# A change to a kernel

A Trainium2 kernel in Tile for eight cores. Each change is traced through the code before it is run; then its result is given, and at the end why.

## The inputs

From the reference program:

~~~python
kernel_name = 'mk_xattn_ffn_d1_seqx_r2_9a55a3'
~~~

The reference program's inputs, by name, type and shape, before any split over the cores:

~~~text
x: bfloat16 [2, 2048, 512]
ctx_1024: bfloat16 [2, 77, 512]
L0_xattn_Wq: bfloat16 [512, 512]
L0_xattn_bq: bfloat16 [512]
L0_xattn_Wk: bfloat16 [512, 512]
L0_xattn_bk: bfloat16 [512]
L0_xattn_Wv: bfloat16 [512, 512]
L0_xattn_bv: bfloat16 [512]
L0_xattn_Wo: bfloat16 [512, 512]
L0_xattn_bo: bfloat16 [512]
L0_ffn_Wg: bfloat16 [512, 2048]
L0_ffn_bg: bfloat16 [2048]
L0_ffn_Wu: bfloat16 [512, 2048]
L0_ffn_bu: bfloat16 [2048]
L0_ffn_Wd: bfloat16 [2048, 512]
L0_ffn_bd: bfloat16 [512]
L0_ffn_Wq: bfloat16 [512, 512]
L0_ffn_keys: bfloat16 [4, 64, 2, 64]
L0_ffn_down_embed: bfloat16 [2048, 512]
L0_ffn_up_embed: bfloat16 [2048, 512]
~~~

## The kernel

This version passes the check below.

~~~python
from contextlib import ExitStack
import concourse.bass as bass
from concourse import mybir
BF = mybir.dt.bfloat16
F32 = mybir.dt.float32
I32 = mybir.dt.int32
U32 = mybir.dt.uint32
ALU = mybir.AluOpType
ACTF = mybir.ActivationFunctionType
AX = mybir.AxisListType
H = 16
E = 32
S = 77
D = 512
NT = 4
SCALE = E ** -0.5
def input_shard_spec():
    return {
        "x": ("core_a", ("core_b", "hbm"), None),
        "ctx_1024": ("core_a", None, None),
    }
def kernel(tc, ins, outs):
    nc = tc.nc
    out = outs[0]
    pe, dve, act, pool, sp = nc.tensor, nc.vector, nc.scalar, nc.gpsimd, nc.sync
    with ExitStack() as st:
        cst = st.enter_context(tc.tile_pool(name="cst", bufs=1))
        wk = st.enter_context(tc.tile_pool(name="wk", bufs=2))
        est = ExitStack()
        ear = est.enter_context(tc.tile_pool(name="ear", bufs=1))
        ps2 = st.enter_context(tc.tile_pool(name="ps2", bufs=2, space=bass.MemoryType.PSUM))
        ps1 = st.enter_context(tc.tile_pool(name="ps1", bufs=4, space=bass.MemoryType.PSUM))
        def w2():
            return ps2.tile([128, 2, 512], F32, name="w2", tag="w2")
        def w1(dt=F32):
            return ps1.tile([128, 512 if dt == F32 else 1024], dt, name="w1", tag="w1")
        act.preload_act_table_set("natural_log_exp_and_others")
        x_sb = ear.tile([128, NT, D], BF, name="x_sb")
        for T in range(NT):
            sp.dma_start(out=x_sb[:, T, :], in_=ins["x"][0, T * 128:T * 128 + 128, :])
        def load_w(eng, key, kc, n, name, pool_=cst, tag=None, bufs=1, parts=1):
            t = pool_.tile([128, kc, n], BF, name=name, tag=tag or name, bufs=bufs)
            src = ins[key][:, :].rearrange("(c p) n -> p c n", p=128)
            if parts > 1 and kc == 4:
                m = n // parts
                for i in range(parts):
                    eng.dma_start(out=t[:, :, i * m:i * m + m], in_=src[:, :, i * m:i * m + m])
            elif parts > 1:
                m = kc // parts
                for i in range(parts):
                    eng.dma_start(out=t[:, i * m:i * m + m, :], in_=src[:, i * m:i * m + m, :])
            else:
                eng.dma_start(out=t[:], in_=src)
            return t
        ctx_sb = ear.tile([S, D], BF, name="ctx_sb")
        act.dma_start(out=ctx_sb[:], in_=ins["ctx_1024"][0, :, :])
        bias_n = ear.tile([40, 128], BF, name="bias_n")
        for i, (key, n) in enumerate([("L0_xattn_bq", 4), ("L0_xattn_bk", 4), ("L0_ffn_bg", 16), ("L0_ffn_bu", 16)]):
            o = [0, 4, 8, 24][i]
            act.dma_start(out=bias_n[o:o + n, :], in_=ins[key][:].rearrange("(c p) -> c p", p=128))
        ident = cst.tile([128, 128], BF, name="ident")
        dve.memset(ident[:], 1.0)
        pool.affine_select(out=ident[:], in_=ident[:], pattern=[[-1, 128]], compare_op=ALU.is_equal,
                           fill=0.0, base=0, channel_multiplier=1)
        kbd = ear.tile([128, 4, 4, S], BF, name="kbd")
        dve.memset(kbd[:], 0.0)
        vaug = ear.tile([S, H, E + 1], BF, name="vaug")
        dve.memset(vaug[:, :, E:E + 1], 1.0)
        gbd = ear.tile([128, 4, 128], BF, name="gbd")
        dve.memset(gbd[:], 0.0)
        eps = cst.tile([128, 1], F32, name="eps")
        dve.memset(eps[:], 1e-5)
        sel = ear.tile([16, H, S], BF, name="sel")
        pool.tensor_copy(sel[:], ident[0:16, 0:16].unsqueeze(2).to_broadcast([16, H, S]))
        wk_n = load_w(sp, "L0_xattn_Wk", 4, D, "wk_n", ear, "nat", 4)
        wq_n = load_w(sp, "L0_xattn_Wq", 4, D, "wq_n", ear, "nat", 4)
        wv_n = load_w(sp, "L0_xattn_Wv", 4, D, "wv_n", ear, "nat", 4)
        wo_n = load_w(sp, "L0_xattn_Wo", 4, D, "wo_n", ear, "nat", 4)
        bo_b = ear.tile([128, D], BF, name="bo_b")
        pool.dma_start(out=bo_b[:], in_=ins["L0_xattn_bo"][:].partition_broadcast(128))
        bv_b = ear.tile([S, D], BF, name="bv_b")
        pool.dma_start(out=bv_b[:], in_=ins["L0_xattn_bv"][:].partition_broadcast(S))
        keys_n = ear.tile([64, 2, 4, 64], BF, name="keys_n")
        for p in range(2):
            pool.dma_start(out=keys_n[:, p], in_=ins["L0_ffn_keys"][:, :, p, :].rearrange("h k n -> k h n"))
        bd_b = ear.tile([128, D], BF, name="bd_b")
        pool.dma_start(out=bd_b[:], in_=ins["L0_ffn_bd"][:].partition_broadcast(128))
        wf_n = load_w(sp, "L0_ffn_Wq", 4, D, "wf_n", ear, "nat", 4)
        wg = load_w(sp, "L0_ffn_Wg", 4, 2048, "wg", parts=2)
        wu = load_w(sp, "L0_ffn_Wu", 4, 2048, "wu", parts=2)
        dn_n = load_w(sp, "L0_ffn_down_embed", 16, D, "dn_n", cst, "hs", parts=2)
        wd = load_w(sp, "L0_ffn_Wd", 16, D, "wd")
        up = load_w(sp, "L0_ffn_up_embed", 16, D, "up")
        iota_f = wk.tile([128, 128], F32, name="iota_f", bufs=1)
        pool.iota(iota_f[:], pattern=[[1, 128]], base=0, channel_multiplier=0, allow_small_or_imprecise_dtypes=True)
        iota_b = cst.tile([128, 128], BF, name="iota_b")
        pool.tensor_copy(iota_b[:], iota_f[:])
        def ln(src, dst):
            stt = wk.tile([128, 6], F32, name="bn6")
            dve.bn_stats(stt[:], src)
            mv = wk.tile([128, 2], F32, name="bn2")
            dve.bn_aggr(mv[:], stt[:])
            lnv = wk.tile([128, 1], F32, name="lnv")
            act.activation(lnv[:], mv[:, 1:2], ACTF.Ln, bias=eps[:], scale=1.0)
            rstd = wk.tile([128, 1], F32, name="rstd")
            act.activation(rstd[:], lnv[:], ACTF.Exp, scale=-0.5)
            dve.tensor_scalar(dst, src, mv[:, 0:1], rstd[:], op0=ALU.subtract, op1=ALU.mult)
        xn = ear.tile([128, NT, D], BF, name="xn", tag="xa")
        xnT = ear.tile([128, 4, 512], BF, name="xnT")
        def transpose_tile(src, dst, copy):
            pt = w1(BF)
            for dc in range(4):
                pe.transpose(pt[:, dc * 128:dc * 128 + 128], src[:, dc * 128:dc * 128 + 128], ident[:])
            copy(dst, pt[:, 0:512].rearrange("p (c t) -> p c t", c=4))
        def transpose_w(src, name, copy2):
            dst = ear.tile([128, 4, 512], BF, name=name, tag="natT", bufs=4)
            for dc in range(4):
                pt = w1(BF)
                for oc in range(4):
                    pe.transpose(pt[:, oc * 128:oc * 128 + 128], src[:, oc, dc * 128:dc * 128 + 128], ident[:])
                copy2[dc % 2](dst[:, dc, :], pt[:, 0:512])
            return dst
        vc, ac_ = dve.tensor_copy, act.copy
        for T in range(NT):
            ln(x_sb[:, T, :], xn[:, T, :])
        bias_p = w1(BF)
        pe.transpose(bias_p[:, 0:40], bias_n[:], ident[0:40, 0:40])
        bias = cst.tile([128, 40], F32, name="bias")
        ac_(bias[:], bias_p[:, 0:40])
        ctxT = ear.tile([128, 4, S], BF, name="ctxT")
        pt = w1(BF)
        for dc in range(4):
            pe.transpose(pt[:, dc * 128:dc * 128 + S], ctx_sb[:, dc * 128:dc * 128 + 128], ident[0:S, 0:S])
        ac_(ctxT[:], pt[:, 0:512].rearrange("p (c t) -> p c t", c=4)[:, :, 0:S])
        for T in range(NT):
            transpose_tile(xn[:, T, :], xnT[:, :, T * 128:T * 128 + 128], ac_)
        wkT = transpose_w(wk_n, "wkT", (ac_, ac_))
        for oc in range(4):
            pk = w1()
            for dc in range(4):
                pe.matmul(pk[:, 0:S], wkT[:, dc, oc * 128:oc * 128 + 128], ctxT[:, dc, :], start=dc == 0, stop=dc == 3)
            for g in range(4):
                o, i, b = (kbd[32 * g:32 * g + 32, oc, g, :], pk[32 * g:32 * g + 32, 0:S],
                           bias[32 * g:32 * g + 32, 4 + oc:5 + oc])
                if g % 2:
                    dve.tensor_scalar(o, i, b, None, op0=ALU.add)
                else:
                    act.activation(o, i, ACTF.Identity, bias=b, scale=1.0)
        wqT = transpose_w(wq_n, "wqT", (ac_, vc))
        qT = ear.tile([128, 4, 512], BF, name="qT")
        for oc in range(4):
            pq = w1()
            for dc in range(4):
                pe.matmul(pq[:], wqT[:, dc, oc * 128:oc * 128 + 128], xnT[:, dc, :], start=dc == 0, stop=dc == 3)
            if oc % 2:
                act.activation(qT[:, oc, :], pq[:], ACTF.Identity, bias=bias[:, oc:oc + 1], scale=1.0)
            else:
                dve.tensor_scalar(qT[:, oc, :], pq[:], bias[:, oc:oc + 1], None, op0=ALU.add)
        x1 = cst.tile([128, NT, D], F32, name="x1")
        for T in range(NT):
            pool.tensor_tensor(x1[:, T, :], x_sb[:, T, :], bo_b[:], op=ALU.add)
        hT = cst.tile([128, 4, 512], BF, name="hT")
        hb = ear.tile([128, NT, D], BF, name="hb")
        at = ear.tile([128, NT, D], BF, name="at", tag="xa")
        nm = ear.tile([128, NT, H], BF, name="nm")
        wvT = woT = None
        for hf in range(2):
            c0 = hf * 256
            pn = w1(BF)
            for T in (2 * hf, 2 * hf + 1):
                for half in range(2):
                    pm = w2()
                    for j in range(2):
                        oc = 2 * half + j
                        pe.matmul(pm[:, j, 0:4 * S], qT[:, oc, T * 128:T * 128 + 128],
                                  kbd[:, oc, :, :], start=True, stop=True)
                    dve.tensor_reduce(nm[:, T, 8 * half:8 * half + 8].rearrange("p (a b) -> p a b", a=2),
                                      pm[:, :, 0:4 * S].rearrange("p j (g s) -> p j g s", g=4),
                                      axis=AX.X, op=ALU.max, negate=True)
                pe.transpose(pn[0:16, (T % 2) * 128:(T % 2) * 128 + 128], nm[:, T, :], ident[:])
            nmT = ear.tile([16, 256], BF, name="nmT", bufs=2)
            dve.tensor_copy(nmT[:], pn[0:16, 0:256])
            if hf == 0:
                wvT = transpose_w(wv_n, "wvT", (ac_, vc))
                pv = w1()
                for dc in range(4):
                    pe.matmul(pv[0:S, :], ctxT[:, dc, :], wvT[:, dc, :], start=dc == 0, stop=dc == 3)
                dve.tensor_tensor(vaug[:, :, 0:E], pv[0:S, :].rearrange("p (h e) -> p h e", h=H),
                                  bv_b[:].rearrange("p (h e) -> p h e", h=H), op=ALU.add)
            PT = ear.tile([S, H, 256], BF, name="PT", bufs=2)
            for oc in range(4):
                pp = w2()
                ppv = pp[0:S].rearrange("p j (a t) -> p (j a) t", a=2)
                for g in range(4):
                    h = 4 * oc + g
                    pe.matmul(ppv[:, g, :], kbd[:, oc, g, :], qT[:, oc, c0:c0 + 256], start=True, stop=False)
                    pe.matmul(ppv[:, g, :], sel[:, h, :], nmT[:], start=False, stop=True)
                act.activation(PT[:, 4 * oc:4 * oc + 4, :], ppv, ACTF.Exp, scale=SCALE)
            if hf == 0:
                woT = transpose_w(wo_n, "woT", (ac_, vc))
            for T in (2 * hf, 2 * hf + 1):
                po = w2()
                for h in range(H):
                    pe.matmul(po[:, h // 8, (h % 8) * 33:(h % 8) * 33 + 33], PT[:, h, (T % 2) * 128:(T % 2) * 128 + 128],
                              vaug[:, h, :], start=True, stop=True)
                pov = po[:, :, 0:264].rearrange("p j (h e) -> p j h e", h=8)
                rs = wk.tile([128, 2, 8, 1], F32, name="rs")
                dve.reciprocal(rs[:], pov[:, :, :, 32:33])
                for j in range(2):
                    dve.tensor_tensor(at[:, T, j * 256:j * 256 + 256].rearrange("p (h e) -> p h e", h=8),
                                      pov[:, j, :, 0:32], rs[:, j].to_broadcast([128, 8, 32]), op=ALU.mult)
                atT = ear.tile([128, 4, 128], BF, name="atT", bufs=2)
                transpose_tile(at[:, T, :], atT[:], ac_)
                px = w1()
                for oc in range(4):
                    pe.matmul(px[:], atT[:, oc, :], woT[:, oc, :], start=oc == 0, stop=oc == 3)
                dve.tensor_tensor(x1[:, T, :], px[:], x1[:, T, :], op=ALU.add)
                ln(x1[:, T, :], hb[:, T, :])
                transpose_tile(hb[:, T, :], hT[:, :, T * 128:T * 128 + 128], ac_)
                pool.tensor_tensor(x1[:, T, :], x1[:, T, :], bd_b[:], op=ALU.add)
        wfT = transpose_w(wf_n, "wfT", (ac_, ac_))
        pkk = w1(BF)
        for p in range(2):
            for hp in range(2):
                c = p * 2 + hp
                pe.transpose(pkk[:, c * 64:c * 64 + 64], keys_n[:, p, 2 * hp:2 * hp + 2, :].rearrange("k h n -> k (h n)"),
                             ident[0:64, 0:64])
        for j in range(2):
            ac_(gbd[64 * j:64 * j + 64, :, 64 * j:64 * j + 64],
                pkk[64 * j:64 * j + 64, 0:256].rearrange("p (c k) -> p c k", c=4))
        G = cst.tile([128, 4, 512], BF, name="G")
        for dc in range(4):
            pg = w1()
            for c in range(4):
                pe.matmul(pg[:, c * 128:c * 128 + 128], wfT[:, c, dc * 128:dc * 128 + 128], gbd[:, c, :],
                          start=True, stop=True)
            ac_(G[:, dc, :], pg[:])
        est.close()
        lat = st.enter_context(tc.tile_pool(name="lat", bufs=1, reuse_waits="tile"))
        Rt = []
        for i in range(2):
            r = lat.tile([128, 32, 4, 16], BF, name=f"R{i}")
            pool.memset(r[:], 0.0)
            Rt.append(r)
        CT = lat.tile([128, 16, 512], BF, name="CT")
        def topk(T, v8, i8, s8, k8):
            t = T % 2
            psim = w1()
            for dc in range(4):
                pe.matmul(psim[:], hT[:, dc, T * 128:T * 128 + 128], G[:, dc, :], start=dc == 0, stop=dc == 3)
            sim = wk.tile([128, 512], F32, name="sim")
            ac_(sim[:], psim[:])
            for j in range(8):
                dve.max(v8[:, t, j, :], sim[:, j * 64:j * 64 + 64])
                dve.max_index(i8[:, t, j, :], v8[:, t, j, :], sim[:, j * 64:j * 64 + 64])
            alls = wk.tile([128, 4, 8, 8], F32, name="alls")
            dve.tensor_tensor(alls[:], v8[:, t, 0:4, :].unsqueeze(3).to_broadcast([128, 4, 8, 8]),
                              v8[:, t, 4:8, :].unsqueeze(2).to_broadcast([128, 4, 8, 8]), op=ALU.add)
            for h in range(4):
                a64 = alls[:, h].rearrange("p a b -> p (a b)")
                dve.max(s8[:, t, h, :], a64)
                dve.max_index(k8[:, t, h, :], s8[:, t, h, :], a64)
        def picks(v8, i8, s8, k8):
            NH = 8
            N = NH * 8
            tmp = lambda shape, dt, name: lat.tile(shape, dt, name=name, bufs=1)
            s8f = s8[:].rearrange("p t h k -> p (t h) k")
            e8 = tmp([128, NH, 8], F32, "e8")
            dve.tensor_tensor(e8[:], s8f, s8f[:, :, 0:1].to_broadcast([128, NH, 8]), op=ALU.subtract)
            act.activation(e8[:], e8[:], ACTF.Exp)
            z8 = tmp([128, NH, 1], F32, "z8")
            dve.tensor_reduce(z8[:, :, 0], e8[:], axis=AX.X, op=ALU.add)
            dve.reciprocal(z8[:], z8[:])
            w8 = tmp([128, N], F32, "w8")
            dve.tensor_tensor(w8[:].rearrange("p (n k) -> p n k", k=8), e8[:], z8[:].to_broadcast([128, NH, 8]),
                              op=ALU.mult)
            i8f = tmp([128, 2, 8, 8], BF, "i8f")
            dve.tensor_copy(i8f[:], i8[:])
            gat = []
            for half in range(2):
                ai = tmp([128, N], U32, f"ai{half}")
                k8f = k8[:].rearrange("p t h k -> p (t h k)")
                if half == 0:
                    dve.tensor_scalar(ai[:], k8f, 3, None, op0=ALU.logical_shift_right)
                else:
                    dve.tensor_scalar(ai[:], k8f, 7, None, op0=ALU.bitwise_and)
                af = tmp([128, N], BF, f"af{half}")
                dve.tensor_copy(af[:], ai[:])
                oh = tmp([128, N, 8], BF, f"oh{half}")
                dve.tensor_tensor(oh[:], af[:].unsqueeze(2).to_broadcast([128, N, 8]),
                                  iota_b[:, 0:8].unsqueeze(1).to_broadcast([128, N, 8]), op=ALU.is_equal)
                for t in range(2):
                    o = oh[:, t * 32:t * 32 + 32, :].rearrange("p (h k) a -> p h k a", h=4)
                    dve.tensor_tensor(o, o, i8f[:, t, 4 * half:4 * half + 4, :].unsqueeze(2).to_broadcast([128, 4, 8, 8]),
                                      op=ALU.mult)
                g = tmp([128, N], F32, f"g{half}")
                dve.tensor_reduce(g[:], oh[:], axis=AX.X, op=ALU.add)
                gat.append(g)
            idx = tmp([128, N], F32, "idx")
            dve.scalar_tensor_tensor(idx[:], gat[0][:], 64.0, gat[1][:], op0=ALU.mult, op1=ALU.add)
            idi = tmp([128, N], I32, "idi")
            dve.tensor_scalar(idi[:], idx[:], 2047.0, None, op0=ALU.min)
            idT = tmp([128, N], I32, "idT")
            dve.transpose(idT[:], idi[:])
            wT = tmp([128, N], F32, "wT")
            dve.transpose(wT[:], w8[:])
            vi = tmp([128, N], I32, "vi")
            dve.tensor_scalar(vi[:], idT[:], 127, None, op0=ALU.bitwise_and)
            ci = tmp([128, N], I32, "ci")
            dve.tensor_scalar(ci[:], idT[:], 7, None, op0=ALU.logical_shift_right)
            v2 = lat.tile([128, N, 2], BF, name="v2", bufs=2)
            dve.tensor_copy(v2[:], vi[:].unsqueeze(2).to_broadcast([128, N, 2]))
            c2 = lat.tile([128, N, 2], BF, name="c2", bufs=2)
            dve.tensor_copy(c2[:], ci[:].unsqueeze(2).to_broadcast([128, N, 2]))
            wb = lat.tile([128, N], BF, name="wb", bufs=2)
            dve.tensor_copy(wb[:], wT[:])
            return v2, c2, wb
        def onehots(T, v2, c2, wb):
            t = T % 2
            L = lat.tile([128, 32, 64, 2], BF, name="L", bufs=2)
            dve.tensor_tensor(L[:], iota_b[:].rearrange("p (v o) -> p v o", o=2).unsqueeze(1).to_broadcast([128, 32, 64, 2]),
                              v2[:, t * 32:t * 32 + 32, :].unsqueeze(2).to_broadcast([128, 32, 64, 2]), op=ALU.is_equal)
            oc = wk.tile([128, 32, 8, 2], BF, name="oc")
            dve.tensor_tensor(oc[:], iota_b[:, 0:16].rearrange("p (v o) -> p v o", o=2).unsqueeze(1).to_broadcast([128, 32, 8, 2]),
                              c2[:, t * 32:t * 32 + 32, :].unsqueeze(2).to_broadcast([128, 32, 8, 2]), op=ALU.is_equal)
            R = Rt[T % 2]
            for q in range(4):
                p0 = 32 * q
                pool.tensor_tensor(R[p0:p0 + 32, :, q, :], oc[p0:p0 + 32].rearrange("p g a o -> p g (a o)"),
                                   wb[p0:p0 + 32, t * 32:t * 32 + 32].unsqueeze(2).to_broadcast([32, 32, 16]), op=ALU.mult)
            return L, R
        def combine(T, L, R):
            for half in range(2):
                pc = w2()
                pcv = pc[:].rearrange("p a (g u) -> p (a g) u", u=64)
                for gg in range(16):
                    g = half * 16 + gg
                    pe.matmul(pcv[:, gg, :], L[:, g].rearrange("p v o -> p (v o)"), R[:, g].rearrange("p q c -> p (q c)"),
                              start=True, stop=True)
                pr = pcv.rearrange("p g (q c) -> p q c g", q=4)
                for q in range(4):
                    t0 = T * 128 + q * 32 + half * 16
                    act.copy(CT[:, :, t0:t0 + 16], pr[:, q])
        def route(hf):
            v8 = lat.tile([128, 2, 8, 8], F32, name="v8", bufs=2)
            i8 = lat.tile([128, 2, 8, 8], U32, name="i8", bufs=2)
            s8 = lat.tile([128, 2, 4, 8], F32, name="s8", bufs=2)
            k8 = lat.tile([128, 2, 4, 8], U32, name="k8", bufs=2)
            for T in (2 * hf, 2 * hf + 1):
                topk(T, v8, i8, s8, k8)
            return picks(v8, i8, s8, k8)
        pk0 = route(0)
        pk1 = route(1)
        hm = lat.tile([128, 16, 512], BF, name="hm")
        dnT = cst.tile([128, 4, 2048], BF, name="dnT")
        def mlp(f):
            pp = w2()
            for j, w in enumerate((wg, wu)):
                for dc in range(4):
                    pe.matmul(pp[:, j, :], w[:, dc, f * 128:f * 128 + 128], hT[:, dc, :], start=dc == 0, stop=dc == 3)
            sg = wk.tile([128, 512], BF, name="sg")
            act.activation(sg[:], pp[:, 0, :], ACTF.Silu, bias=bias[:, 8 + f:9 + f], scale=1.0)
            dve.scalar_tensor_tensor(hm[:, f, :], pp[:, 1, :], bias[:, 24 + f:25 + f], sg[:], op0=ALU.add, op1=ALU.mult)
        def down_t(c):
            pt = w1(BF)
            for dc in range(4):
                pe.transpose(pt[:, dc * 128:dc * 128 + 128], dn_n[:, c, dc * 128:dc * 128 + 128], ident[:])
            ac_(dnT[:, :, c * 128:c * 128 + 128], pt[:, 0:512].rearrange("p (c t) -> p c t", c=4))
        for f in range(16):
            mlp(f)
            down_t(f)
            if f == 4:
                lr = [onehots(0, *pk0), onehots(1, *pk0)]
            if f == 8:
                combine(0, *lr[0])
            if f == 10:
                combine(1, *lr[1])
                lr += [onehots(2, *pk1), onehots(3, *pk1)]
        combine(2, *lr[2])
        combine(3, *lr[3])
        hs = cst.tile([128, 16, 512], BF, name="hs", tag="hs")
        for c in range(0, 16, 2):
            pp = w2()
            for j in range(2):
                for dc in range(4):
                    pe.matmul(pp[:, j, :], dnT[:, dc, (c + j) * 128:(c + j) * 128 + 128], hT[:, dc, :],
                              start=dc == 0, stop=dc == 3)
            act.activation(hs[:, c:c + 2, :], pp[:], ACTF.Silu)
            dve.tensor_tensor(hs[:, c:c + 2, :], hs[:, c:c + 2, :], CT[:, c:c + 2, :], op=ALU.mult)
        y = lat.tile([128, NT, D], BF, name="y")
        ev = [cst.tile([128, 2, 8, D], BF, name="evA", tag="wg"), cst.tile([128, 2, 8, D], BF, name="evB", tag="wu")]
        ov = out[:, :, :].flatten_outer_dims().rearrange("(r t p) d -> p r t d", r=8, p=128)
        with tc.collective(replica_groups=[list(range(8))], shared_outs=[ev[0][:], ev[1][:]], sems=NT) as cc:
            for T in range(NT):
                py = w1()
                n = 0
                for a, w in ((hm, wd), (hs, up)):
                    for f in range(16):
                        pe.matmul(py[:], a[:, f, T * 128:T * 128 + 128], w[:, f, :], start=n == 0, stop=n == 31)
                        n += 1
                dve.tensor_tensor(y[:, T, :], py[:], x1[:, T, :], op=ALU.add)
                dst = ev[T // 2][:, T % 2]
                cc.remote_dma_broadcast_einops(dst, y[:, T, :], remote_sem=cc.sems[T], repeat="R p f -> S p R f")
            for T in range(NT):
                dst = ev[T // 2][:, T % 2]
                cc.wait_inc(cc.sems[T], 16, acquire=[dst])
                for r0 in (0, 4):
                    (sp if r0 else act).dma_start(out=ov[:, r0:r0 + 4, T], in_=dst[:, r0:r0 + 4])
~~~

## The check

Each version is built for the chip and then run in the instruction-level simulator with its race detector on. The run must end, and the outputs must be finite and agree with the reference within bounds. A version can fail by a data race, a semaphore race, a deadlock, NaN or inf, wrong values, a read of memory that it has not written, or a refusal by the build. The simulator fills memory that was never written with NaN and refuses most reads of bytes that still belong to an earlier tile. Tile gives a tile its slot at its first write; tiles of one tag take their slots in the order in which the code first writes them, while other ready work may be reordered; a deadlock over slots is found when the kernel is built. The race detector takes semaphore waits and drains, with what follows from them, as order. Queue order serves between TensorE's matmuls and transposes, except in the row-tile case below; on another engine it does not order a compute instruction's write after an earlier compute instruction's read, whatever the distance. It also counts as data races, when nothing orders them, two engines on one PSUM bank and 32-partition quadrant, reads included; two matmuls from different row tiles of one tiling mode into one bank and quadrant; and two Pool instructions in which different Q7 cores both read or both write the same 16 partitions, the cores being counted from each operand's start partition. A wait on an engine's compute instruction covers its earlier compute instructions. Most reads of SBUF or PSUM bytes last written under another tensor's name are refused, padding included.

## Change 1, to the kernel above

~~~diff
--- before.py
+++ after.py
@@ -34,63 +34,67 @@
             return ps2.tile([128, 2, 512], F32, name="w2", tag="w2")
         def w1(dt=F32):
             return ps1.tile([128, 512 if dt == F32 else 1024], dt, name="w1", tag="w1")
-        act.preload_act_table_set("natural_log_exp_and_others")
+        act.preload_act_table_set("exp_and_others")
         x_sb = ear.tile([128, NT, D], BF, name="x_sb")
         for T in range(NT):
-            sp.dma_start(out=x_sb[:, T, :], in_=ins["x"][0, T * 128:T * 128 + 128, :])
-        def load_w(eng, key, kc, n, name, pool_=cst, tag=None, bufs=1, parts=1):
-            t = pool_.tile([128, kc, n], BF, name=name, tag=tag or name, bufs=bufs)
-            src = ins[key][:, :].rearrange("(c p) n -> p c n", p=128)
-            if parts > 1 and kc == 4:
-                m = n // parts
-                for i in range(parts):
-                    eng.dma_start(out=t[:, :, i * m:i * m + m], in_=src[:, :, i * m:i * m + m])
-            elif parts > 1:
-                m = kc // parts
-                for i in range(parts):
-                    eng.dma_start(out=t[:, i * m:i * m + m, :], in_=src[:, i * m:i * m + m, :])
-            else:
-                eng.dma_start(out=t[:], in_=src)
-            return t
+            (sp, act)[T % 2].dma_start(out=x_sb[:, T, :], in_=ins["x"][0, T * 128:T * 128 + 128, :])
         ctx_sb = ear.tile([S, D], BF, name="ctx_sb")
         act.dma_start(out=ctx_sb[:], in_=ins["ctx_1024"][0, :, :])
-        bias_n = ear.tile([40, 128], BF, name="bias_n")
-        for i, (key, n) in enumerate([("L0_xattn_bq", 4), ("L0_xattn_bk", 4), ("L0_ffn_bg", 16), ("L0_ffn_bu", 16)]):
-            o = [0, 4, 8, 24][i]
-            act.dma_start(out=bias_n[o:o + n, :], in_=ins[key][:].rearrange("(c p) -> c p", p=128))
+        def load_w(eng, key, kc, n, name, pool_=cst, parts=1):
+            t = pool_.tile([128, kc, n], BF, name=name)
+            src = ins[key][:, :].rearrange("(c p) n -> p c n", p=128)
+            m = n // parts
+            for i in range(parts):
+                eng.dma_start(out=t[:, :, i * m:i * m + m], in_=src[:, :, i * m:i * m + m])
+            return t
+        def load_t(key, n, name, pool_=ear):
+            t = pool_.tile([128, 4, n], BF, name=name)
+            sp.dma_start(out=t[:], in_=ins[key][:, :], transpose=True)
+            return t
+        wkT = load_t("L0_xattn_Wk", D, "wkT")
+        wqT = load_t("L0_xattn_Wq", D, "wqT")
+        wvT = load_t("L0_xattn_Wv", D, "wvT")
+        wfT = load_t("L0_ffn_Wq", D, "wfT")
+        woT = load_t("L0_xattn_Wo", D, "woT")
+        wg = load_w(sp, "L0_ffn_Wg", 4, 2048, "wg", parts=2)
+        wu = load_w(sp, "L0_ffn_Wu", 4, 2048, "wu", parts=2)
+        dnT = load_t("L0_ffn_down_embed", 2048, "dnT", cst)
+        wd = load_w(sp, "L0_ffn_Wd", 16, D, "wd")
+        up = load_w(sp, "L0_ffn_up_embed", 16, D, "up")
         ident = cst.tile([128, 128], BF, name="ident")
         dve.memset(ident[:], 1.0)
         pool.affine_select(out=ident[:], in_=ident[:], pattern=[[-1, 128]], compare_op=ALU.is_equal,
                            fill=0.0, base=0, channel_multiplier=1)
         kbd = ear.tile([128, 4, 4, S], BF, name="kbd")
         dve.memset(kbd[:], 0.0)
-        vaug = ear.tile([S, H, E + 1], BF, name="vaug")
-        dve.memset(vaug[:, :, E:E + 1], 1.0)
-        gbd = ear.tile([128, 4, 128], BF, name="gbd")
-        dve.memset(gbd[:], 0.0)
-        eps = cst.tile([128, 1], F32, name="eps")
-        dve.memset(eps[:], 1e-5)
-        sel = ear.tile([16, H, S], BF, name="sel")
-        pool.tensor_copy(sel[:], ident[0:16, 0:16].unsqueeze(2).to_broadcast([16, H, S]))
-        wk_n = load_w(sp, "L0_xattn_Wk", 4, D, "wk_n", ear, "nat", 4)
-        wq_n = load_w(sp, "L0_xattn_Wq", 4, D, "wq_n", ear, "nat", 4)
-        wv_n = load_w(sp, "L0_xattn_Wv", 4, D, "wv_n", ear, "nat", 4)
-        wo_n = load_w(sp, "L0_xattn_Wo", 4, D, "wo_n", ear, "nat", 4)
+        mhalf = cst.tile([128, 1], F32, name="mhalf")
+        dve.memset(mhalf[:], -0.5)
+        ones = ear.tile([128, 128], BF, name="ones")
+        dve.memset(ones[:], 1.0)
+        bk_r = ear.tile([1, D], BF, name="bk_r")
+        pool.dma_start(out=bk_r[:], in_=ins["L0_xattn_bk"][:].unsqueeze(0))
+        bias_n = ear.tile([36, 128], BF, name="bias_n")
+        for key, o, n in (("L0_xattn_bq", 0, 4), ("L0_ffn_bg", 4, 16), ("L0_ffn_bu", 20, 16)):
+            pool.dma_start(out=bias_n[o:o + n, :], in_=ins[key][:].rearrange("(c p) -> c p", p=128))
         bo_b = ear.tile([128, D], BF, name="bo_b")
         pool.dma_start(out=bo_b[:], in_=ins["L0_xattn_bo"][:].partition_broadcast(128))
         bv_b = ear.tile([S, D], BF, name="bv_b")
         pool.dma_start(out=bv_b[:], in_=ins["L0_xattn_bv"][:].partition_broadcast(S))
+        nm = ear.tile([128, NT, 4, 32], BF, name="nm")
+        pool.memset(nm[:], 0.0)
+        sel = ear.tile([128, 4, S], BF, name="sel")
+        pool.memset(sel[:], 1.0)
+        for g in range(4):
+            p0 = 32 * g
+            pool.affine_select(out=sel[p0:p0 + 32], in_=sel[p0:p0 + 32], pattern=[[-1, 4], [0, S]],
+                               compare_op=ALU.is_equal, fill=0.0, base=0, channel_multiplier=1)
         keys_n = ear.tile([64, 2, 4, 64], BF, name="keys_n")
         for p in range(2):
             pool.dma_start(out=keys_n[:, p], in_=ins["L0_ffn_keys"][:, :, p, :].rearrange("h k n -> k h n"))
+        gbd = ear.tile([128, 4, 128], BF, name="gbd")
+        pool.memset(gbd[:], 0.0)
         bd_b = ear.tile([128, D], BF, name="bd_b")
         pool.dma_start(out=bd_b[:], in_=ins["L0_ffn_bd"][:].partition_broadcast(128))
-        wf_n = load_w(sp, "L0_ffn_Wq", 4, D, "wf_n", ear, "nat", 4)
-        wg = load_w(sp, "L0_ffn_Wg", 4, 2048, "wg", parts=2)
-        wu = load_w(sp, "L0_ffn_Wu", 4, 2048, "wu", parts=2)
-        dn_n = load_w(sp, "L0_ffn_down_embed", 16, D, "dn_n", cst, "hs", parts=2)
-        wd = load_w(sp, "L0_ffn_Wd", 16, D, "wd")
-        up = load_w(sp, "L0_ffn_up_embed", 16, D, "up")
         iota_f = wk.tile([128, 128], F32, name="iota_f", bufs=1)
         pool.iota(iota_f[:], pattern=[[1, 128]], base=0, channel_multiplier=0, allow_small_or_imprecise_dtypes=True)
         iota_b = cst.tile([128, 128], BF, name="iota_b")
@@ -100,33 +104,19 @@
             dve.bn_stats(stt[:], src)
             mv = wk.tile([128, 2], F32, name="bn2")
             dve.bn_aggr(mv[:], stt[:])
-            lnv = wk.tile([128, 1], F32, name="lnv")
-            act.activation(lnv[:], mv[:, 1:2], ACTF.Ln, bias=eps[:], scale=1.0)
             rstd = wk.tile([128, 1], F32, name="rstd")
-            act.activation(rstd[:], lnv[:], ACTF.Exp, scale=-0.5)
+            pool.scalar_tensor_tensor(rstd[:], mv[:, 1:2], 1e-5, mhalf[:], op0=ALU.add, op1=ALU.pow)
             dve.tensor_scalar(dst, src, mv[:, 0:1], rstd[:], op0=ALU.subtract, op1=ALU.mult)
-        xn = ear.tile([128, NT, D], BF, name="xn", tag="xa")
+        xn = ear.tile([128, NT, D], BF, name="xn")
         xnT = ear.tile([128, 4, 512], BF, name="xnT")
         def transpose_tile(src, dst, copy):
             pt = w1(BF)
             for dc in range(4):
                 pe.transpose(pt[:, dc * 128:dc * 128 + 128], src[:, dc * 128:dc * 128 + 128], ident[:])
             copy(dst, pt[:, 0:512].rearrange("p (c t) -> p c t", c=4))
-        def transpose_w(src, name, copy2):
-            dst = ear.tile([128, 4, 512], BF, name=name, tag="natT", bufs=4)
-            for dc in range(4):
-                pt = w1(BF)
-                for oc in range(4):
-                    pe.transpose(pt[:, oc * 128:oc * 128 + 128], src[:, oc, dc * 128:dc * 128 + 128], ident[:])
-                copy2[dc % 2](dst[:, dc, :], pt[:, 0:512])
-            return dst
         vc, ac_ = dve.tensor_copy, act.copy
         for T in range(NT):
             ln(x_sb[:, T, :], xn[:, T, :])
-        bias_p = w1(BF)
-        pe.transpose(bias_p[:, 0:40], bias_n[:], ident[0:40, 0:40])
-        bias = cst.tile([128, 40], F32, name="bias")
-        ac_(bias[:], bias_p[:, 0:40])
         ctxT = ear.tile([128, 4, S], BF, name="ctxT")
         pt = w1(BF)
         for dc in range(4):
@@ -134,19 +124,18 @@
         ac_(ctxT[:], pt[:, 0:512].rearrange("p (c t) -> p c t", c=4)[:, :, 0:S])
         for T in range(NT):
             transpose_tile(xn[:, T, :], xnT[:, :, T * 128:T * 128 + 128], ac_)
-        wkT = transpose_w(wk_n, "wkT", (ac_, ac_))
+        bias_p = w1(BF)
+        pe.transpose(bias_p[:, 0:36], bias_n[:], ident[0:36, 0:36])
+        bias = cst.tile([128, 36], F32, name="bias")
+        ac_(bias[:], bias_p[:, 0:36])
+        pk = w1()
+        pkv = pk[:, 0:4 * S].rearrange("p (c s) -> p c s", c=4)
         for oc in range(4):
-            pk = w1()
-            for dc in range(4):
-                pe.matmul(pk[:, 0:S], wkT[:, dc, oc * 128:oc * 128 + 128], ctxT[:, dc, :], start=dc == 0, stop=dc == 3)
-            for g in range(4):
-                o, i, b = (kbd[32 * g:32 * g + 32, oc, g, :], pk[32 * g:32 * g + 32, 0:S],
-                           bias[32 * g:32 * g + 32, 4 + oc:5 + oc])
-                if g % 2:
-                    dve.tensor_scalar(o, i, b, None, op0=ALU.add)
-                else:
-                    act.activation(o, i, ACTF.Identity, bias=b, scale=1.0)
-        wqT = transpose_w(wq_n, "wqT", (ac_, vc))
+            for dc in range(4):
+                pe.matmul(pkv[:, oc, :], wkT[:, dc, oc * 128:oc * 128 + 128], ctxT[:, dc, :], start=dc == 0, stop=False)
+            pe.matmul(pkv[:, oc, :], bk_r[:, oc * 128:oc * 128 + 128], ones[0:1, 0:S], start=False, stop=True)
+        for g in range(4):
+            (ac_, vc)[g % 2](kbd[32 * g:32 * g + 32, :, g, :], pkv[32 * g:32 * g + 32])
         qT = ear.tile([128, 4, 512], BF, name="qT")
         for oc in range(4):
             pq = w1()
@@ -159,66 +148,73 @@
         x1 = cst.tile([128, NT, D], F32, name="x1")
         for T in range(NT):
             pool.tensor_tensor(x1[:, T, :], x_sb[:, T, :], bo_b[:], op=ALU.add)
+        vv = ear.tile([S, D], BF, name="vv")
         hT = cst.tile([128, 4, 512], BF, name="hT")
         hb = ear.tile([128, NT, D], BF, name="hb")
-        at = ear.tile([128, NT, D], BF, name="at", tag="xa")
-        nm = ear.tile([128, NT, H], BF, name="nm")
-        wvT = woT = None
-        for hf in range(2):
-            c0 = hf * 256
+        G = cst.tile([128, 4, 512], BF, name="G")
+        def values():
+            pv = w1()
+            for dc in range(4):
+                pe.matmul(pv[0:S, :], ctxT[:, dc, :], wvT[:, dc, :], start=dc == 0, stop=dc == 3)
+            dve.tensor_tensor(vv[:], pv[0:S, :], bv_b[:], op=ALU.add)
+        def row_max(hf):
             pn = w1(BF)
             for T in (2 * hf, 2 * hf + 1):
-                for half in range(2):
-                    pm = w2()
-                    for j in range(2):
-                        oc = 2 * half + j
-                        pe.matmul(pm[:, j, 0:4 * S], qT[:, oc, T * 128:T * 128 + 128],
-                                  kbd[:, oc, :, :], start=True, stop=True)
-                    dve.tensor_reduce(nm[:, T, 8 * half:8 * half + 8].rearrange("p (a b) -> p a b", a=2),
-                                      pm[:, :, 0:4 * S].rearrange("p j (g s) -> p j g s", g=4),
+                for oc in range(4):
+                    pm = w1()
+                    pe.matmul(pm[:, 0:4 * S], qT[:, oc, T * 128:T * 128 + 128], kbd[:, oc, :, :], start=True, stop=True)
+                    dve.tensor_reduce(nm[:, T, :, oc], pm[:, 0:4 * S].rearrange("p (g s) -> p g s", g=4),
                                       axis=AX.X, op=ALU.max, negate=True)
-                pe.transpose(pn[0:16, (T % 2) * 128:(T % 2) * 128 + 128], nm[:, T, :], ident[:])
-            nmT = ear.tile([16, 256], BF, name="nmT", bufs=2)
-            dve.tensor_copy(nmT[:], pn[0:16, 0:256])
-            if hf == 0:
-                wvT = transpose_w(wv_n, "wvT", (ac_, vc))
-                pv = w1()
-                for dc in range(4):
-                    pe.matmul(pv[0:S, :], ctxT[:, dc, :], wvT[:, dc, :], start=dc == 0, stop=dc == 3)
-                dve.tensor_tensor(vaug[:, :, 0:E], pv[0:S, :].rearrange("p (h e) -> p h e", h=H),
-                                  bv_b[:].rearrange("p (h e) -> p h e", h=H), op=ALU.add)
+                pe.transpose(pn[:, (T % 2) * 128:(T % 2) * 128 + 128], nm[:, T].rearrange("p g o -> p (g o)"), ident[:])
+            nmT = ear.tile([128, 256], BF, name="nmT", bufs=2)
+            dve.tensor_copy(nmT[:], pn[:, 0:256])
+            return nmT
+        def probs(hf, nmT):
+            c0 = hf * 256
             PT = ear.tile([S, H, 256], BF, name="PT", bufs=2)
             for oc in range(4):
-                pp = w2()
-                ppv = pp[0:S].rearrange("p j (a t) -> p (j a) t", a=2)
+                pp = [w2(), w2()]
                 for g in range(4):
-                    h = 4 * oc + g
-                    pe.matmul(ppv[:, g, :], kbd[:, oc, g, :], qT[:, oc, c0:c0 + 256], start=True, stop=False)
-                    pe.matmul(ppv[:, g, :], sel[:, h, :], nmT[:], start=False, stop=True)
-                act.activation(PT[:, 4 * oc:4 * oc + 4, :], ppv, ACTF.Exp, scale=SCALE)
-            if hf == 0:
-                woT = transpose_w(wo_n, "woT", (ac_, vc))
+                    p0 = 32 * g
+                    pe.matmul(pp[g // 2][0:S, g % 2, 0:256], kbd[p0:p0 + 32, oc, g, :], qT[p0:p0 + 32, oc, c0:c0 + 256],
+                              start=True, stop=False, tile_position=(p0, 0))
+                for g in range(4):
+                    p0 = 32 * g
+                    pe.matmul(pp[g // 2][0:S, g % 2, 0:256], sel[p0:p0 + 32, oc, :], nmT[p0:p0 + 32, :],
+                              start=False, stop=True, tile_position=(p0, 0))
+                for j in range(2):
+                    h = 4 * oc + 2 * j
+                    act.activation(PT[:, h:h + 2, :], pp[j][0:S, :, 0:256], ACTF.Exp, scale=SCALE)
+            return PT
+        def attend(hf, PT):
+            atT = ear.tile([128, 4, 256], BF, name="atT", bufs=2)
+            for o2 in range(2):
+                po = w2()
+                for oc in (2 * o2, 2 * o2 + 1):
+                    c = (oc % 2) * 256
+                    for k in range(2):
+                        for g in range(4):
+                            h = 4 * oc + g
+                            pe.matmul(po[32 * g:32 * g + 32, k, c:c + 256], ones[0:S, 0:32] if k else vv[:, h * 32:h * 32 + 32],
+                                      PT[:, h, :], start=True, stop=True, tile_position=(0, 32 * g))
+                rs = wk.tile([128, 512], F32, name="rs")
+                dve.reciprocal(rs[:], po[:, 1, :])
+                dve.tensor_tensor(atT[:, 2 * o2:2 * o2 + 2, :].rearrange("p c t -> p (c t)"), po[:, 0, :], rs[:], op=ALU.mult)
             for T in (2 * hf, 2 * hf + 1):
-                po = w2()
-                for h in range(H):
-                    pe.matmul(po[:, h // 8, (h % 8) * 33:(h % 8) * 33 + 33], PT[:, h, (T % 2) * 128:(T % 2) * 128 + 128],
-                              vaug[:, h, :], start=True, stop=True)
-                pov = po[:, :, 0:264].rearrange("p j (h e) -> p j h e", h=8)
-                rs = wk.tile([128, 2, 8, 1], F32, name="rs")
-                dve.reciprocal(rs[:], pov[:, :, :, 32:33])
-                for j in range(2):
-                    dve.tensor_tensor(at[:, T, j * 256:j * 256 + 256].rearrange("p (h e) -> p h e", h=8),
-                                      pov[:, j, :, 0:32], rs[:, j].to_broadcast([128, 8, 32]), op=ALU.mult)
-                atT = ear.tile([128, 4, 128], BF, name="atT", bufs=2)
-                transpose_tile(at[:, T, :], atT[:], ac_)
                 px = w1()
                 for oc in range(4):
-                    pe.matmul(px[:], atT[:, oc, :], woT[:, oc, :], start=oc == 0, stop=oc == 3)
+                    pe.matmul(px[:], atT[:, oc, (T % 2) * 128:(T % 2) * 128 + 128], woT[:, oc, :], start=oc == 0, stop=oc == 3)
                 dve.tensor_tensor(x1[:, T, :], px[:], x1[:, T, :], op=ALU.add)
                 ln(x1[:, T, :], hb[:, T, :])
                 transpose_tile(hb[:, T, :], hT[:, :, T * 128:T * 128 + 128], ac_)
                 pool.tensor_tensor(x1[:, T, :], x1[:, T, :], bd_b[:], op=ALU.add)
-        wfT = transpose_w(wf_n, "wfT", (ac_, ac_))
+        nmA = row_max(0)
+        values()
+        pA = probs(0, nmA)
+        nmB = row_max(1)
+        attend(0, pA)
+        pB = probs(1, nmB)
+        attend(1, pB)
         pkk = w1(BF)
         for p in range(2):
             for hp in range(2):
@@ -228,7 +224,6 @@
         for j in range(2):
             ac_(gbd[64 * j:64 * j + 64, :, 64 * j:64 * j + 64],
                 pkk[64 * j:64 * j + 64, 0:256].rearrange("p (c k) -> p c k", c=4))
-        G = cst.tile([128, 4, 512], BF, name="G")
         for dc in range(4):
             pg = w1()
             for c in range(4):
@@ -243,13 +238,15 @@
             pool.memset(r[:], 0.0)
             Rt.append(r)
         CT = lat.tile([128, 16, 512], BF, name="CT")
-        def topk(T, v8, i8, s8, k8):
+        def simil(T):
+            psim = w1()
+            for dc in range(4):
+                pe.matmul(psim[:], hT[:, dc, T * 128:T * 128 + 128], G[:, dc, :], start=dc == 0, stop=dc == 3)
+            sim = lat.tile([128, 512], F32, name="sim", bufs=NT)
+            ac_(sim[:], psim[:])
+            return sim
+        def topk(T, sim, v8, i8, s8, k8):
             t = T % 2
-            psim = w1()
-            for dc in range(4):
-                pe.matmul(psim[:], hT[:, dc, T * 128:T * 128 + 128], G[:, dc, :], start=dc == 0, stop=dc == 3)
-            sim = wk.tile([128, 512], F32, name="sim")
-            ac_(sim[:], psim[:])
             for j in range(8):
                 dve.max(v8[:, t, j, :], sim[:, j * 64:j * 64 + 64])
                 dve.max_index(i8[:, t, j, :], v8[:, t, j, :], sim[:, j * 64:j * 64 + 64])
@@ -347,48 +344,38 @@
             s8 = lat.tile([128, 2, 4, 8], F32, name="s8", bufs=2)
             k8 = lat.tile([128, 2, 4, 8], U32, name="k8", bufs=2)
             for T in (2 * hf, 2 * hf + 1):
-                topk(T, v8, i8, s8, k8)
+                topk(T, sims[T], v8, i8, s8, k8)
             return picks(v8, i8, s8, k8)
-        pk0 = route(0)
-        pk1 = route(1)
+        sims = [simil(T) for T in range(NT)]
         hm = lat.tile([128, 16, 512], BF, name="hm")
-        dnT = cst.tile([128, 4, 2048], BF, name="dnT")
         def mlp(f):
             pp = w2()
             for j, w in enumerate((wg, wu)):
                 for dc in range(4):
                     pe.matmul(pp[:, j, :], w[:, dc, f * 128:f * 128 + 128], hT[:, dc, :], start=dc == 0, stop=dc == 3)
             sg = wk.tile([128, 512], BF, name="sg")
-            act.activation(sg[:], pp[:, 0, :], ACTF.Silu, bias=bias[:, 8 + f:9 + f], scale=1.0)
-            dve.scalar_tensor_tensor(hm[:, f, :], pp[:, 1, :], bias[:, 24 + f:25 + f], sg[:], op0=ALU.add, op1=ALU.mult)
-        def down_t(c):
-            pt = w1(BF)
-            for dc in range(4):
-                pe.transpose(pt[:, dc * 128:dc * 128 + 128], dn_n[:, c, dc * 128:dc * 128 + 128], ident[:])
-            ac_(dnT[:, :, c * 128:c * 128 + 128], pt[:, 0:512].rearrange("p (c t) -> p c t", c=4))
-        for f in range(16):
-            mlp(f)
-            down_t(f)
-            if f == 4:
-                lr = [onehots(0, *pk0), onehots(1, *pk0)]
-            if f == 8:
-                combine(0, *lr[0])
-            if f == 10:
-                combine(1, *lr[1])
-                lr += [onehots(2, *pk1), onehots(3, *pk1)]
-        combine(2, *lr[2])
-        combine(3, *lr[3])
-        hs = cst.tile([128, 16, 512], BF, name="hs", tag="hs")
-        for c in range(0, 16, 2):
+            act.activation(sg[:], pp[:, 0, :], ACTF.Silu, bias=bias[:, 4 + f:5 + f], scale=1.0)
+            dve.scalar_tensor_tensor(hm[:, f, :], pp[:, 1, :], bias[:, 20 + f:21 + f], sg[:], op0=ALU.add, op1=ALU.mult)
+        hs = cst.tile([128, 16, 512], BF, name="hs")
+        def expert(c):
             pp = w2()
             for j in range(2):
                 for dc in range(4):
                     pe.matmul(pp[:, j, :], dnT[:, dc, (c + j) * 128:(c + j) * 128 + 128], hT[:, dc, :],
                               start=dc == 0, stop=dc == 3)
             act.activation(hs[:, c:c + 2, :], pp[:], ACTF.Silu)
+        for f in range(16):
+            mlp(f)
+        for c in range(0, 16, 2):
+            expert(c)
+        for hf in range(2):
+            pk_ = route(hf)
+            for T in (2 * hf, 2 * hf + 1):
+                combine(T, *onehots(T, *pk_))
+        for c in range(0, 16, 2):
             dve.tensor_tensor(hs[:, c:c + 2, :], hs[:, c:c + 2, :], CT[:, c:c + 2, :], op=ALU.mult)
         y = lat.tile([128, NT, D], BF, name="y")
-        ev = [cst.tile([128, 2, 8, D], BF, name="evA", tag="wg"), cst.tile([128, 2, 8, D], BF, name="evB", tag="wu")]
+        ev = [cst.tile([128, 2, 8, D], BF, name="evA", tag="dnT"), cst.tile([128, 2, 8, D], BF, name="evB", tag="wg")]
         ov = out[:, :, :].flatten_outer_dims().rearrange("(r t p) d -> p r t d", r=8, p=128)
         with tc.collective(replica_groups=[list(range(8))], shared_outs=[ev[0][:], ev[1][:]], sems=NT) as cc:
             for T in range(NT):
~~~

### Trace

1. Hunks in order.
- The ACT table preload names another set, and `x_sb` loads alternate between `sp` and `act`.
- Natural weight loads plus PE transposes become `load_t` DMA transposes into `wkT`, `wqT`, `wvT`, `wfT`, `woT`, `dnT`.
- `mhalf`, `ones`, `bk_r` are new; `bias_n` has 36 rows; `nm` is [128,NT,4,32]; `sel` is [128,4,S] through `affine_select`; `gbd` is cleared on Pool.
- `ln` uses one Pool add-and-pow.
- K projection goes into one bank `pk`, with the bias as a K=1 matmul.
- `row_max`, `probs` (row tiles) and `attend` (column tiles) replace the old attention.
- `sim` moves to `lat` with bufs=4; mlp, expert and combine are reordered; `ev` takes tags "dnT" and "wg".

2. Transposed loads. The old code built `dst[:, dc, oc*128...]` from `src[:, oc, dc*128...]`, so wT[p,c,r] = W[r, c*128+p]. `sp.dma_start(out=t[:], in_=ins[key][:, :], transpose=True)` gives out [128,4,n] from [n,512], the same map if the 512 transposed rows fold as (c p). The Trainium skill requires HWDGE, a 2-byte dtype, an SBUF destination and a partition count that is a multiple of 16: SP, BF and 128 satisfy these. All six are on one queue, so two transposing streams never meet. How the builder accepts a three-dimensional destination is not printed; this stays a residual risk.

3. `ln`. `pool.scalar_tensor_tensor(rstd[:], mv[:, 1:2], 1e-5, mhalf[:], op0=ALU.add, op1=ALU.pow)` computes (var+1e-5)^(-0.5). All operands are SBUF F32 [128,1], so Pool's lack of a PSUM port does not matter. `mhalf` is written by `dve.memset` beforehand. The old Ln and Exp(-0.5x) gave the same value. The Trainium skill does not say whether Pool takes pow here.

4. Bias indices. Rows 0-3 hold bq, 4-19 bg, 20-35 bu. Uses: `bias[:, oc:oc+1]`, `bias[:, 4 + f:5 + f]` (f=15 gives 19), `bias[:, 20 + f:21 + f]` (f=15 gives 35). They match, and `ident[0:36, 0:36]` fits.

5. K projection. `pkv[:, oc, :]` occupies columns 77*oc to 77*oc+76, 308 in all, one bank. Does each `start=dc == 0` destroy an earlier group? It clears bits, not data, and the previous group ended with `stop=True`. The K=1 product adds bk[o] to every context column. Its single row is a different tiling mode from K=128, so no two row tiles of one mode meet. Copies by ACT (g=0,2) and DVE (g=1,3) touch different quadrants of `pk`; `kbd` off-diagonal blocks keep the memset zeros. Closed.

6. `row_max`. For each oc, `pm[:, 0:308]` holds four heads; `nm[:, T, :, oc]` writes columns 32g+oc. The transpose puts head (oc,g) on partition 32g+oc; the other partitions are zeros from `pool.memset(nm[:], 0.0)`. Does `pn` block the four w1 slots? Its first write follows four `pm` first writes, each released by its reduce; afterwards three slots still rotate for the second T. No cycle.

7. `sel`. If channels count from the operand's start, partition 32g+o is 1 where o equals oc. That selects exactly the negated maximum. Were they counted absolutely, groups above 0 would merely lack the shift, which softmax cancels. The Pool core question: memset writes partitions 32-47 by core 2, while `sel[32:64]` is handled from core 0. The select reads and rewrites those bytes, so there is a tracked dependency and Tile emits the wait. The following `gbd` memset touches other bytes without a data dependency on the selects. The original has a similar pair: the R1 memset on all partitions and the write `R[32:64]` into R0, with no printed dependency between them, and it passes. That shows such a pair alone need not fail, though the schedule around `gbd` differs, so some risk remains.

8. `probs`. `pp = [w2(), w2()]` is four banks. g=0 goes to tile 0 bank 0, g=1 to tile 0 bank 1, g=2 to tile 1 bank 0, g=3 to tile 1 bank 1. Do different row tiles share a bank? Row tiles 0, 32, 64, 96 each own one, and the `sel` matmul for g returns to the same bank with the same tile position, start=False. For oc=1 the slots rotate back to the same order, after the Exp reads. K=32 against the diagonal block equals the old 128-row product. `PT[:, h:h + 2, :]` with h=4*oc+2*j receives g=2j and 2j+1. Last trip oc=3, j=1 gives heads 14 and 15. Closed.

9. `attend`. Output partitions 32g..32g+31, bank k, columns c..c+255 with c=0 or 256; tile position (0,32g) matches the output start. Each bank is filled in all 128 partitions and 512 columns before `dve.reciprocal(rs[:], po[:, 1, :])`. start=True on the second oc clears bits of finished sums only. The multiply has one PSUM input and one SBUF input. Feature order oc*128+32g+e equals h*32+e, so `woT[:, oc, :]` matches. `ones` and `vv` are written before use; 77 rows cover all of `PT`.

10. Space, in bytes per partition. `cst`: six weight-size tiles 98304, `x1`, `hT`, `G` 16384, small ones about 704: 115392. `wk`: 10944, with `rs` at 4096 and `sim` gone. `lat`: R 8192, CT 16384, sim 8192, L 16384, hm 16384, y 4096, the rest about 10016: 79648. Total 205984 against about 212992. `ear`, near 75 KiB, is smaller than `lat`. It fits.

11. Tail. `sims` has four slots for four tiles. The order onehots, combine per T keeps L within two slots. All experts write `hs` before the `CT` multiply, and every CT column is written by the four combines. `evA` takes `dnT` (16384 bytes, last read by `expert(14)`), `evB` takes `wg`, last read by mlp(15); both readers precede the collective, and Tile's release orders them.

12. The exclusion of a PSUM clash rests on the bank assignment of step 8, the riskiest new access, closed by `pp[g // 2][0:S, g % 2, 0:256]`. What remains is build acceptance of the Pool pow and the three-dimensional transposed destination, and the Pool core pairing around `gbd`. No printed line shows a failure, so a pass is forecast.

Verdict before the run: it passes the check (chance of passing: 71 in 100).

### Result

The version was refused by the build.

~~~text
ValueError: I-184: Engine Pool is invalid for TensorScalarPtr instruction. Must be DVE. A scalar_tensor_tensor runs only on the Vector engine (DVE), and the compiler refuses the program. Use nc.vector.scalar_tensor_tensor
~~~

## Trying a fix

Step 3 named this line and left open whether Pool accepts pow there. Message I-184 objects to engine Pool on a TensorScalarPtr instruction, the form of `scalar_tensor_tensor`, whatever the operator. The repair splits the add off to `dve.tensor_scalar` and keeps pow with `mhalf` on Pool as a `tensor_tensor`.

~~~diff
--- before.py
+++ after.py
@@ -106,5 +106,6 @@
             dve.bn_aggr(mv[:], stt[:])
             rstd = wk.tile([128, 1], F32, name="rstd")
-            pool.scalar_tensor_tensor(rstd[:], mv[:, 1:2], 1e-5, mhalf[:], op0=ALU.add, op1=ALU.pow)
+            dve.tensor_scalar(mv[:, 1:2], mv[:, 1:2], 1e-5, None, op0=ALU.add)
+            pool.tensor_tensor(rstd[:], mv[:, 1:2], mhalf[:], op=ALU.pow)
             dve.tensor_scalar(dst, src, mv[:, 0:1], rstd[:], op0=ALU.subtract, op1=ALU.mult)
         xn = ear.tile([128, NT, D], BF, name="xn")
~~~

Both instruction forms already occur on their engines in the passing kernel, and no `scalar_tensor_tensor` is left on Pool. The value stays (var+1e-5)^(-0.5), the mean in column 0 of `mv` is untouched, and no space is added. Open are the pow operator on Pool, and faults that the refusal may have hidden: the three-dimensional transposed destination and the Pool instructions that start at partitions 32 to 96 beside the full-width memset of `gbd`. Chance of passing: 52 in 100.

The patched version passed the check.

The run confirms the split: pow on Pool is accepted as a `tensor_tensor`, and the transposed loads and the Pool work around `gbd` pass in the same version (the patched version was not run on a chip). The patch cures the fault for the check, since the refused instruction is gone. It gives up the single-instruction form and puts the add on the Vector engine.

## Why change 1 failed

The rule that decides the case comes from the build's message: a scalar_tensor_tensor is taken on the Vector engine alone, whatever its two operations, memories or dtypes. Before the change `ln` issued no such instruction. It formed the value with two `act.activation` calls, and the kernel's two uses of the form, for `idx` and `hm`, were on `dve`.

On a chip. The build refuses this version, so no program exists and nothing reaches a chip.

The trace in hindsight. Step 3 went wrong. It quoted the line, checked that "All operands are SBUF F32 [128,1]" and that `mhalf` is written beforehand, and asked whether Pool takes pow, but not whether Pool takes a `scalar_tensor_tensor`. The patched version keeps pow on Pool, in a `tensor_tensor`, so the doubt fell on the operation instead of on the instruction form and its engine.

The kernel before the change gave a sign: each `scalar_tensor_tensor` there is issued from `dve`, while Pool's compute instructions are `tensor_tensor`, `tensor_copy`, `memset`, `iota` and `affine_select`. The added line was the first use of that form on Pool, which makes it suspect though not proof of a refusal. Step 12 listed the Pool pow as a remaining doubt, then let the pass stand.

Step 2's doubt about the transposed destination and step 7's about `gbd` did not stop the patched version, which keeps both.

Step 7's count of the cores holds. With cores counted from the operand's start, partition 32 of `sel[p0:p0 + 32]` belongs to core 0, against core 2 in the memset. The dependency between them closes that pair.

To carry over. When a change moves an elementwise step to Pool, check the instruction form against the engine as well as the operand memories; by this build's message a scalar_tensor_tensor is accepted on the Vector engine only.
